# A change to a kernel

A Trainium2 kernel in raw Bass. Each change is traced through the code before it is run; then its result is given, and at the end why.

## The inputs

The reference program's inputs, by name, type and shape:

~~~text
x: float32 [8, 128, 512]
ctx_4096: float32 [8, 128, 512]
mask_1x1xSxS2_ff0: float32 [1, 1, 128, 128]
L0_xattn_Wq: float32 [512, 512]
L0_xattn_Wk: float32 [512, 128]
L0_xattn_Wv: float32 [512, 128]
L0_xattn_Wo: float32 [512, 512]
L0_ffn_W_base: float32 [512, 512]
L0_ffn_b_base: float32 [512]
L0_ffn_W_router: float32 [8, 512]
L0_ffn_A_stack: float32 [8, 16, 512]
L0_ffn_B_stack: float32 [8, 512, 16]
L1_xattn_Wq: float32 [512, 512]
L1_xattn_bq: float32 [512]
L1_xattn_Wk: float32 [512, 512]
L1_xattn_bk: float32 [512]
L1_xattn_Wv: float32 [512, 512]
L1_xattn_bv: float32 [512]
L1_xattn_interference: float32 [16, 4, 4]
L1_xattn_amp: float32 [1]
L1_xattn_Wo: float32 [512, 512]
L1_xattn_bo: float32 [512]
L1_ffn_W_base: float32 [512, 512]
L1_ffn_b_base: float32 [512]
L1_ffn_W_router: float32 [8, 512]
L1_ffn_b_router: float32 [8]
L1_ffn_lora_A: float32 [8, 512, 16]
L1_ffn_lora_B: float32 [8, 16, 512]
L2_ffn_w1: int32 [5504, 64]
L2_ffn_s1: float32 [11008]
L2_ffn_w2: int32 [5504, 64]
L2_ffn_s2: float32 [11008]
L2_ffn_w3: int32 [5504, 64]
L2_ffn_s3: float32 [11008]
L3_xattn_q_proj_w: float32 [4096, 512]
L3_xattn_k_proj_w: float32 [1024, 512]
L3_xattn_v_proj_w: float32 [1024, 512]
L3_xattn_o_proj_w: float32 [512, 4096]
L3_xattn_q_norm_w: float32 [128]
L3_xattn_k_norm_w: float32 [128]
L3_ffn_route_w: float32 [8, 512]
L3_ffn_A: float32 [8, 16, 512]
L3_ffn_Bw: float32 [8, 512, 16]
~~~

## The kernel

This version passes the check below. Parts that the changes do not touch are left out, as marked.

~~~python
from contextlib import ExitStack
import numpy as np
import concourse.bass as bass
from concourse import mybir
from concourse.alu_op_type import AluOpType as ALU
ACT = mybir.ActivationFunctionType
AX = mybir.AxisListType
F32 = mybir.dt.float32
F32R = mybir.dt.float32r
F16 = mybir.dt.float16
BF16 = mybir.dt.bfloat16
I32 = mybir.dt.int32
U32 = mybir.dt.uint32
P = 128
B = 8
D = 512
KC = D // P
TOK = B * P
HALF = TOK // 2
HB = B // 2
EPS = 1e-5
EXPERTS, RANK = 8, 16
# ... lines 23 to 30 left out
        ins = nc.tensor.matmul(out, stationary[s], moving[m], start=first and n == 0, stop=last and n == 2)
    return ins
def fp(ap):
    return ap.bitcast(F32)
class NormTransposed:
    def __init__(self, nc, c, t, ctx, xnT, ring):
        def sb(name, shape):
            return ctx.enter_context(nc.sbuf_tensor(t + name, shape, F32))
        self.nc, self.c, self.xnT, self.ring = nc, c, xnT, ring
        self.stats, self.mv = sb("stats", [P, B, 6]), sb("mv", [P, B, 2])
        self.var, self.rstd, self.shift = sb("var", [P, B]), sb("rstd", [P, B]), sb("shift", [P, B])
        self.stats_done, self.mv_done, self.var_ready = c.sem(t + "stats_done"), c.sem(t + "mv_done"), c.sem(t + "var_ready")
        self.rstd_ready = c.sem(t + "rstd_ready")
        self.shift_ready = c.sem(t + "shift_ready")
        self.even_ready, self.odd_ready = c.sem(t + "even_ready"), c.sem(t + "odd_ready")
        self.full = c.sem(t + "xnT_full")
        self.high, self.low = c.sem(t + "xnT_high"), c.sem(t + "xnT_low")
# ... lines 48 to 51 left out
        for half in range(2):
# ... lines 53 to 84 left out
    def on_scalar(self, act):
        nc = self.nc
        def normalised(b):
# ... lines 88 to 90 left out
            nc.scalar.activation(self.ring[b % 3], self.c.x[:, b, :], ACT.Identity, scale=self.rstd[:, b:b + 1],
                                 bias=self.shift[:, b:b + 1]).then_inc(self.even_ready, 1)
# ... lines 93 to 99 left out
        for half in range(2):
# ... lines 101 to 112 left out
def store_output(nc, c, d):
    with ExitStack() as ctx:
        stored = c.sem("out_stored")
        block = ctx.enter_context(nc.Block())
# ... lines 117 to 122 left out
def constants():
# ... lines 124 to 131 left out
    a[:, TRI:TRI + 64] = np.tril(np.ones((8, 8))).reshape(-1)
    a[:, RECK:RECK + 8] = 1.0 / np.arange(1, 9)
    return a
class Place:
    def __init__(self, base, names):
        self.base, self.names = base, names
# ... lines 138 to 154 stand in the diff
    own_kv = layer == 1
    SG = 4 if own_kv else 2
    HEADS = 4 * SG
    DV = P // HEADS
    VW = 3 * DV + 1
# ... lines 160 to 166 stand in the diff
            return ctx.enter_context(nc.sbuf_tensor(t + name, shape, dt))
        def pair(name, shape, dt=F32R):
            return sb(name + "_hi", shape, dt), sb(name + "_lo", shape, dt)
        def sem(name):
            return c.sem(t + name)
        xnT = pair("xnT", [P, KC, TOK])
        if not own_kv:
            with nc.sbuf_tensor(t + "ctx_raw", [P, KC, TOK], F32) as ctx_raw:
                pass
# ... lines 176 to 182 stand in the diff
            wo_raw = sb("wo_raw", [P, D])
            w_nat = sb("w_nat", [P, 3, D])
            inter_raw, inter = sb("inter_raw", [P, KC, 4]), sb("inter", [P, KC, 4])
            amp = sb("amp", [P, 1])
            bias_raw, bias = sb("bias_raw", [P, KC, 3]), sb("bias", [P, 3])
# ... lines 188 to 198 stand in the diff
        once_loaded = sem("once_loaded")
        wq_loaded = sem("wq_loaded")
# ... lines 201 to 203 left out
        wq_split, wo_split = sem("wq_split"), sem("wo_split")
# ... lines 205 to 208 left out
        m_full = sem("m_full")
        m_high = sem("m_high")
        m_free = sem("m_free")
        bias_taken = sem("bias_taken")
# ... lines 213 to 217 left out
        max_ready = sem("max_ready")
# ... lines 219 to 222 left out
        pv_done = sem("pv_done")
        o_step = sem("o_step")
# ... lines 225 to 249 stand in the diff
        ctx_high, ctx_low = sem("ctx_high"), sem("ctx_low")
# ... lines 251 to 257 stand in the diff
                    sp.dma_start(w_nat[:, :, :], d["L1_wqkv"][bass.ds(g, 1)].rearrange("a p w n -> (a p) w n")).then_inc(wq_loaded, 16)
                else:
                    sp.dma_start(wq_raw, d["L0_wq"][bass.ds(g, 1)].rearrange("a p k n -> (a p) k n")).then_inc(wq_loaded, 16)
            def load_wo(g):
                sp.dma_start(wo_raw[:, :], d[f"L{layer}_wo"][bass.ds(g, 1)].rearrange("a p n -> (a p) n")).then_inc(wo_loaded, 16)
            if own_kv:
# ... lines 264 to 277 left out
            if not own_kv:
                sp.wait_ge(kv_split, 2)
            load_wo(0)
            def load_next(g, turn):
                if own_kv:
                    sp.wait_ge(m_free, turn.tile("fb") + 3)
                else:
                    sp.wait_ge(wq_split, g)
                load_wq(g)
# ... lines 287 to 295 stand in the diff
                    c.ones[:, 0:1].unsqueeze(2).broadcast_to([P, raw.shape[1], raw.shape[2]])
                nc.gpsimd.tensor_tensor(parts[0], raw, one, ALU.mult).then_inc(split_high, 1)
                pool.wait_ge(split_high, highs + 1)
                nc.gpsimd.tensor_tensor(parts[1], raw, fp(parts[0]), ALU.subtract).then_inc(done, 1)
            def value_parts(g, turn, half):
                pool.wait_ge(m_free, turn.tile(f"v{half}") + 3)
                for u in range(HB):
                    b = half * HB + u
                    rest = v_rest[:, b, :].rearrange("p (h e) -> p h e", h=HEADS)
                    one = c.ones[:, 0:1].unsqueeze(2).broadcast_to([P, HEADS, DV])
                    nc.gpsimd.tensor_tensor(v_aug[:, b, :, DV:2 * DV], rest, one, ALU.mult).then_inc(v2_ready, 1)
                for u in range(HB):
                    b = half * HB + u
                    rest = v_rest[:, b, :].rearrange("p (h e) -> p h e", h=HEADS)
                    pool.wait_ge(v2_ready, (g if own_kv else 0) * B + (b + 1))
                    nc.gpsimd.tensor_tensor(v_aug[:, b, :, 2 * DV:3 * DV], rest, v_aug[:, b, :, DV:2 * DV],
                                            ALU.subtract).then_inc(v3_ready, 1)
            def masked_copies(g, turn, name, items):
                out, masks = (qT, MASKG) if name[0] == "q" else (kTm, MASKM)
                r, cols = int(name[0] == "k"), slice(int(name[1]) * HALF, (int(name[1]) + 1) * HALF)
                pool.wait_ge(m_free, turn.tile(name) + 3)
                if items is not None:
                    pool.wait_ge(s_full, items)
                each = c.consts[:, masks:masks + 4].unsqueeze(2).broadcast_to([P, 4, HALF])
                for part, done in ((0, masking), (1, masked)):
                    nc.gpsimd.tensor_tensor(out[part][:, :, cols], fp(temp[part][:, r, :]).unsqueeze(1).broadcast_to([P, 4, HALF]), each,
# ... lines 322 to 343 stand in the diff
                pool.wait_ge(constants_set, 2)
            nc.gpsimd.memset(v_aug[:, :, :, VW - 1:VW], 1.0).then_inc(ones_set, 1)
            norm.on_gpsimd(pool)
            pool.sem_inc(masked, 2)
            if own_kv:
                masked_copies(0, Turn(None), "q0", None)
                masked_copies(0, Turn(None), "k0", None)
                value_parts(0, Turn(None), 0)
                pool.wait_ge(bias_loaded, 16)
                pool.wait_ge(norm.low, B)
                for b in range(B):
                    nc.gpsimd.tensor_tensor(c.x[:, b, :], c.x[:, b, :], out_bias[:, :], ALU.add).then_inc(bias_added, 1)
            else:
                pool.wait_ge(once_loaded, 16)
                split(wkv_raw[:, 0:KC, :], whole(wk), 0, kv_split)
                split(wkv_raw[:, KC:2 * KC, :], whole(wv), 1, kv_split)
                pool.wait_ge(wq_loaded, 16)
# ... lines 361 to 370 stand in the diff
                return turn.bank(name)
            def tile(g, turn, name):
                if name in ("fq", "fk", "fv"):
                    nth = ("fq", "fk", "fv").index(name)
                    if nth == 0:
                        pe.wait_ge(folded, g + 1)
                        pe.wait_ge(wq_loaded, g * 16 + 16)
                    bank = take(turn, name)
# ... lines 379 to 381 left out
                elif name == "fb":
# ... lines 383 to 386 left out
                elif name[0] in "qk":
# ... lines 388 to 394 left out
                    bank = take(turn, name)
                    for k in range(KC):
                        ins = split_passes(nc, bank[:, :], [x[:, k, :] for x in w],
                                           [x[:, k, half * HALF:(half + 1) * HALF] for x in rhs], k == 0, k == KC - 1)
                else:
                    half = int(name[1])
                    if own_kv and half == 0:
                        pe.wait_ge(m_free, turn.tile("fv") + 3)
                    bank = take(turn, name)
                    for u in range(HB):
                        cols = slice((half * HB + u) * P, (half * HB + u + 1) * P)
                        for k in range(KC):
# ... lines 407 to 414 stand in the diff
                            half = n // (N // 2)
                            if own_kv:
                                pe.wait_ge(masked, g * 4 + (2 * half + 4))
# ... lines 418 to 424 stand in the diff
                        tok = slice(b * P, (b + 1) * P)
                        keys_of = slice(0, 4) if own_kv else slice(4 * s, 4 * s + 4)
# ... lines 427 to 440 stand in the diff
                        if s == 0:
                            pe.wait_ge(o_free, g * B + (b + 1))
                        if i == 0:
                            pe.wait_ge(ones_set, 1)
                        if i in (0, N // 2):
                            half = i // (N // 2)
                            pe.wait_ge(v3_ready, g * B + (half + 1) * HB if own_kv else B)
# ... lines 448 to 468 stand in the diff
                        tile(g, turn, name)
                    if more:
                        for name in early_at.get(n, []):
                            tile(g + 1, turn, name)
            if not own_kv:
                pe.wait_ge(consts_loaded, 16)
            norm.on_tensor(pe)
            if not own_kv:
                pe.wait_ge(ctx_low, KC)
# ... lines 478 to 495 stand in the diff
                bank = turn.bank(name)
                if name == "fb":
                    return
                act.wait_ge(m_full, turn.tile(name) + 1)
                if name[0] == "f":
                    w = {"fq": wq, "fk": wk, "fv": wv}[name]
                    nc.scalar.activation(w[0][:, :, :], bank[:, :].rearrange("p (k n) -> p k n", k=KC), ACT.Copy,
                                         scale=SCALE if name == "fq" else 1.0).then_inc(m_high, 1)
                elif name[0] in "qk" and own_kv:
                    if name == "q0":
                        act.wait_ge(m_free, turn.tile("fb") + 3)
# ... lines 507 to 509 left out
                    nc.scalar.activation(temp[0][:, col, :], bank[:, :], ACT.Identity, bias=bias[:, col:col + 1]).then_inc(m_high, 1)
                elif name[0] == "q":
                    half = int(name[1])
                    nc.scalar.activation(qT[0][:, 0, half * HALF:(half + 1) * HALF], bank[:, :], ACT.Copy, scale=SCALE).then_inc(m_high, 1)
                else:
                    for u in range(HB):
                        src = bank[:, u * P:(u + 1) * P]
                        out = v_aug[:, int(name[1]) * HB + u, :, 0:DV]
                        if own_kv:
                            src = src.rearrange("p (h e m) -> p h m e", h=4, m=4)
                            out = out.rearrange("p (h m) e -> p h m e", h=4)
                        else:
# ... lines 522 to 544 stand in the diff
                    for name in late_at.get(n, []):
                        tile(g, turn, name)
                    if more:
                        for name in early_at.get(n, []):
                            tile(g + 1, turn, name)
            act.sem_inc(p_ready, 2)
            norm.on_scalar(act)
            if not own_kv:
                act.wait_ge(ctx_loaded, 16 * KC)
                for k in range(KC):
                    nc.scalar.copy(c.ctxT[0][:, k, :], ctx_raw[:, k, :]).then_inc(ctx_high, 1)
                act.wait_ge(consts_loaded, 16)
            for name in once + early:
                if name in once and name[0] == "k":
# ... lines 559 to 576 stand in the diff
                nc.vector.tensor_tensor(fold[:, :].rearrange("p (e j) -> p e j", j=4),
                                        c.consts[:, BLOCK4:BLOCK4 + P].rearrange("p (e j) -> p e j", j=4),
                                        inter[:, bass.ds(g, 1), :].broadcast_to([P, P // 4, 4]), ALU.mult).then_inc(fold_step, 1)
                dve.wait_ge(fold_step, g + 1)
                nc.vector.tensor_tensor(fold[:, :], fold[:, :], c.ident, ALU.add).then_inc(folded, 1)
            def tile(g, turn, name):
                bank = turn.bank(name)
                if name == "fb":
                    dve.wait_ge(m_full, turn.tile(name) + 1)
                    nc.vector.tensor_scalar(bias[:, 0:1], bank[:, 0:1], SCALE, None, ALU.mult).then_inc(bias_scaled, 1)
                    nc.vector.tensor_copy(bias[:, 1:3], bank[:, 1:3]).then_inc(m_free, 1)
# ... lines 588 to 597 left out
                        dve.wait_ge(m_free, turn.tile("fb") + 3)
# ... lines 599 to 601 left out
                elif name[0] == "q":
                    cols = slice(int(name[1]) * HALF, (int(name[1]) + 1) * HALF)
                    nc.vector.scalar_tensor_tensor(qT[1][:, 0, cols], bank[:, :], SCALE, fp(qT[0][:, 0, cols]),
                                                   ALU.mult, ALU.subtract).then_inc(m_free, 1)
                else:
                    for u in range(HB):
                        b = int(name[1]) * HB + u
                        src = bank[:, u * P:(u + 1) * P]
                        first, out = v_aug[:, b, :, 0:DV], v_rest[:, b, :]
                        if own_kv:
                            src = src.rearrange("p (h e m) -> p h m e", h=4, m=4)
                            first = first.rearrange("p (h m) e -> p h m e", h=4)
                            out = out.rearrange("p (h m e) -> p h m e", h=4, m=4)
                        else:
                            src = src.rearrange("p (h e) -> p h e", h=HEADS)
# ... lines 617 to 644 stand in the diff
                        nc.vector.tensor_reduce(o_raw[:, r, :].rearrange("p (h e) -> p h e", h=HEADS),
                                                sums[:, :, 0:3 * DV].rearrange("p h (s e) -> p h e s", s=3), AX.X, ALU.add).then_inc(o_step, 1)
                        nc.vector.reciprocal(o_inv[:, r, :].unsqueeze(2), sums[:, :, 3 * DV:VW]).then_inc(o_step, 1)
                        dve.wait_ge(o_step, g * 2 * B + (2 * b + 2))
                        if own_kv:
# ... lines 650 to 652 left out
                        else:
                            out = o_sb[:, r, :].rearrange("p (h e) -> p h e", h=HEADS)
# ... lines 655 to 674 stand in the diff
            norm.stats_on_vector(dve, None if own_kv else x_loaded)
            norm.parts_on_vector(dve)
            if not own_kv:
                for k in range(KC):
                    dve.wait_ge(ctx_high, k + 1)
                    nc.vector.tensor_tensor(c.ctxT[1][:, k, :], ctx_raw[:, k, :], fp(c.ctxT[0][:, k, :]), ALU.subtract).then_inc(ctx_low, 1)
                dve.wait_ge(consts_loaded, 16)
            if own_kv:
# ... lines 683 to 686 left out
            for name in once + early:
                if name in once and name[0] == "k":
# ... lines 689 to 697 stand in the diff
    def __call__(self, ins):
        ins.then_inc(self.sem, 1)
        self.n += 1
        self.eng.wait_ge(self.sem, self.base + self.n)
def moe_ffn(nc, c, d, layer):
    W = HB
    base = layer != 3
    t = f"f{layer}_"
    NA = LR + EXPERTS
    STEPS = {0: 12, 1: 9, 3: 6}[layer]
    with ExitStack() as ctx:
        def sb(name, shape, dt=F32):
            return ctx.enter_context(nc.sbuf_tensor(t + name, shape, dt))
        def pair(name, shape, dt=F32R):
            return sb(name + "_hi", shape, dt), sb(name + "_lo", shape, dt)
# ... lines 713 to 715 left out
        ring = sb("ring", [P, 3, D])
# ... lines 717 to 720 left out
        if base:
# ... lines 722 to 724 left out
            bias = sb("bias", [P, D])
        router_bias = sb("router_bias", [P, EXPERTS])
        logits, top, comb = sb("logits", [P, W, EXPERTS]), sb("top", [P, W, EXPERTS]), sb("comb", [P, W, EXPERTS])
        index, index_f = sb("index", [P, W, EXPERTS], U32), sb("index_f", [P, W, EXPERTS])
# ... lines 729 to 746 left out
        block = ctx.enter_context(nc.Block())
# ... lines 748 to 757 left out
        def _(pool):
            norm.on_gpsimd(pool)
            for i in range(2):
                pool.wait_ge(w_loaded[i], 16)
                one = c.ones[:, 0:1].unsqueeze(2).broadcast_to([P, KC, NA]) if i == 0 else c.ones[:, 0:1].broadcast_to([P, D])
# ... lines 763 to 894 left out
        def sb(name, shape, dt=F32):
            return ctx.enter_context(nc.sbuf_tensor(t + name, shape, dt))
        def pair(name, shape, dt=F32R):
            return sb(name + "_hi", shape, dt), sb(name + "_lo", shape, dt)
# ... lines 899 to 901 left out
        ring = sb("ring", [P, 3, D])
# ... lines 903 to 905 left out
        minus_max, sums, inv = sb("minus_max", [P, W]), sb("sums", [P, W]), sb("inv", [P, W])
        prob = sb("prob", [P, W, P])
        pT = pair("pT", [P, W, P])
        loaded = [sem(f"loaded{b}") for b in range(B)]
        cx_high, cx_low = sem("cx_high"), sem("cx_low")
        s_full, max_ready, p_ready, inv_ready = sem("s_full"), sem("max_ready"), sem("p_ready"), sem("inv_ready")
        pT_full, pT_high, pT_low = sem("pT_full"), sem("pT_high"), sem("pT_low")
        out_full, added = sem("out_full"), sem("added")
        block = ctx.enter_context(nc.Block())
# ... lines 915 to 984 left out
        def sb(name, shape, dt=F32):
            return ctx.enter_context(nc.sbuf_tensor(t + name, shape, dt))
        def pair(name, shape, dt=F32R):
            return sb(name + "_hi", shape, dt), sb(name + "_lo", shape, dt)
# ... lines 989 to 1011 left out
        block = ctx.enter_context(nc.Block())
# ... lines 1013 to 1075 left out
            def high(ch, w):
                act.wait_ge(weight_ready, ch * 3 + (w + 1))
                nc.scalar.copy(parts[w][0][:, :], weight[:, w, :]).then_inc(w_high if w < 2 else w2_high, 1)
# ... lines 1079 to 1138 left out
def wide_head_attention(nc, c, d):
    G, H = 8, 4
    t = "a3_"
    N = B
    TICKS = N + 5
    RING = 4
    LATE = {0: ["q4", "Q3"], 1: ["q5", "Q4"], 2: ["q6", "Q5"], 3: ["q7", "Q6"], 4: ["Q7"]}
    EARLY = {7: ["kv0"], 8: ["kv1", "kv2"], 9: ["kv3", "K0", "q0"], 10: ["K1", "K2", "q1", "Q0"],
             11: ["K3", "q2", "Q1"], 12: ["q3", "Q2"]}
    early = [x for n in sorted(EARLY) for x in EARLY[n]]
    body = []
# ... lines 1150 to 1159 left out
        def __init__(self, g, last=False):
            first = g is None
            names = early if first else [x for x in body if x not in early] if last else body
            def place(f):
                return Place(0 if first else g * len(f(body)) + len(f(early)), f(names))
            self.tile, self.high, self.squared = place(list), place(by_act), place(squared)
            self.bank_shift = RING - len(early) % RING if first else 0
            self.slot_shift = RING - len(squared(early)) % RING if first else 0
            self.names = names
        def bank(self, name):
            return M[(self.names.index(name) + self.bank_shift) % RING]
        def slot(self, name):
            return (squared(self.names).index(name) + self.slot_shift) % RING
    S, PT, OB, M = c.bank[0:2], c.bank[2], c.bank[3], c.bank[4:8]
    with ExitStack() as ctx:
        def sb(name, shape, dt=F32):
            return ctx.enter_context(nc.sbuf_tensor(t + name, shape, dt))
        def pair(name, shape, dt=F32R):
            return sb(name + "_hi", shape, dt), sb(name + "_lo", shape, dt)
# ... lines 1179 to 1182 left out
        wq, wo = pair("wq", [P, KC, H * P]), pair("wo", [P, H * D])
# ... lines 1184 to 1189 left out
        qT = pair("qT", [P, H, TOK])
# ... lines 1191 to 1193 left out
        minus_max, sums, inv = sb("minus_max", [P, 3, H]), sb("sums", [P, 3, H]), sb("inv", [P, 3, H])
        prob = sb("prob", [P, 3, H, P])
        pT = pair("pT", [P, HALF])
        oT = pair("oT", [P, H, P])
# ... lines 1198 to 1202 left out
        m_full = sem("m_full")
        m_high = sem("m_high")
        m_free = sem("m_free")
# ... lines 1206 to 1211 left out
        max_ready, exp_ready, inv_ready = sem("max_ready"), sem("exp_ready"), sem("inv_ready")
# ... lines 1213 to 1218 left out
        block = ctx.enter_context(nc.Block())
# ... lines 1220 to 1242 left out
            def split(g, slab, piece):
                first, pieces, nth = {"wkv": (0, 2, 1), "wq": (2, 4, 2), "wo": (6, 4, 3)}[slab]
                cols = slice(piece * D, (piece + 1) * D)
                if piece == 0:
                    pool.wait_ge(raw_loaded, g * 48 + nth * 16)
                high, low = (x[:, cols] for x in flat[slab])
                nc.gpsimd.tensor_tensor(high, raw[:, cols], c.ones[:, 0:1].broadcast_to([P, D]), ALU.mult).then_inc(raw_high, 1)
                pool.wait_ge(raw_high, g * 10 + (first + piece + 1))
                ins = nc.gpsimd.tensor_tensor(low, raw[:, cols], fp(high), ALU.subtract)
                if piece == pieces - 1:
                    ins.then_inc(raw_split, 1)
# ... lines 1254 to 1377 left out
            def tile(w, name):
                bank, i = w.bank(name), int(name[-1])
                act.wait_ge(m_full, w.tile(name) + 1)
                if name[0] == "q":
                    for h in range(H):
                        ins = nc.scalar.activation(q_tok[:, i % 2, h, :], bank[:, h * P:(h + 1) * P], ACT.Square,
                                                   accum_out=sum_sq[:, w.slot(name), h:h + 1])
                    ins.then_inc(squares_summed, 1)
                elif name[0] == "k":
                    for u in range(2):
                        ins = nc.scalar.activation(k_tok[:, 2 * i + u, :], bank[:, 2 * u * P:(2 * u + 1) * P], ACT.Square, scale=P ** -0.5,
                                                   accum_out=sum_sq[:, w.slot(name), u:u + 1])
                    ins.then_inc(squares_summed, 1)
                elif name[0] == "Q":
                    nc.scalar.activation(qT[0][:, :, i * P:(i + 1) * P], bank[:, :].rearrange("p (h n) -> p h n", h=H), ACT.Copy,
                                         scale=norms[:, 0:1]).then_inc(m_high, 1)
                else:
                    nc.scalar.activation(kT[0][:, 2 * i * P:2 * (i + 1) * P], bank[:, 0:2 * P], ACT.Copy,
                                         scale=norms[:, 1:2]).then_inc(m_high, 1)
# ... lines 1397 to 1433 left out
        def _(dve):
            def tile(w, name):
                bank, i = w.bank(name), int(name[-1])
                if name[0] in "kq":
                    dve.wait_ge(factor_ready, w.squared(name) + 1)
                    slot = w.slot(name)
                if name[0] == "q":
                    nc.vector.tensor_tensor(q_tok[:, i % 2, :, :], bank[:, :].rearrange("p (h n) -> p h n", h=H),
                                            factor[:, slot, :].unsqueeze(2).broadcast_to([P, H, P]), ALU.mult).then_inc(m_free, 1)
                elif name[0] == "k":
                    both = bank[:, :].rearrange("p (b n) -> p b n", b=2)
                    nc.vector.tensor_copy(held_v[:, 2 * i:2 * i + 2, :], both[:, :, P:2 * P]).then_inc(v_held, 1)
                    nc.vector.tensor_tensor(k_tok[:, 2 * i:2 * i + 2, :], both[:, :, 0:P],
                                            factor[:, slot, 0:2].unsqueeze(2).broadcast_to([P, 2, P]), ALU.mult).then_inc(m_free, 1)
                elif name[0] == "Q":
                    tok = slice(i * P, (i + 1) * P)
                    dve.wait_ge(m_high, w.high(name) + 1)
                    nc.vector.scalar_tensor_tensor(qT[1][:, :, tok], bank[:, :].rearrange("p (h n) -> p h n", h=H), norms[:, 0:1],
                                                   fp(qT[0][:, :, tok]), ALU.mult, ALU.subtract).then_inc(m_free, 1)
                else:
                    cols = slice(2 * i * P, 2 * (i + 1) * P)
                    dve.wait_ge(m_high, w.high(name) + 1)
                    nc.vector.scalar_tensor_tensor(kT[1][:, cols], bank[:, 0:2 * P], norms[:, 1:2], fp(kT[0][:, cols]),
                                                   ALU.mult, ALU.subtract).then_inc(m_free, 1)
# ... lines 1458 to 1508 left out
def build(nc, d):
    with ExitStack() as ctx:
        c = Chip()
        in_use = []
        def new_semaphore(name):
            in_use.append(nc.alloc_semaphore(name))
# ... lines 1515 to 1518 left out
            nc.all_engine_barrier()
        c.sem = new_semaphore
# ... lines 1521 to 1528 stand in the diff
            lambda: small_head_attention(nc, c, d, 0),
            lambda: moe_ffn(nc, c, d, 0),
# ... lines 1531 to 1541 left out
def layouts(a):
# ... lines 1543 to 1546 left out
    ctx = f["ctx_4096"]
# ... lines 1548 to 1589 left out
    wq = f["L3_xattn_q_proj_w"].reshape(8, 4 * P, KC, P).transpose(0, 3, 2, 1)
# ... lines 1591 to 1606 left out
~~~

## The check

Each version is built for the chip and then run in the instruction-level simulator with its race detector on. The run must end, and the outputs must be finite and agree with the reference within bounds. A version can fail by a data race, a semaphore race, a deadlock, NaN or inf, wrong values, a read of memory that it has not written, or a refusal by the build. The simulator fills memory that was never written with NaN and refuses most reads of bytes that still belong to an earlier tile.

## Change 1, to the kernel above

~~~diff
--- before.py
+++ after.py
@@ -138,17 +138,27 @@
     def __call__(self, name):
         return self.base + self.names.index(name)
 class Tiles:
-    def __init__(self, banks, ahead, body, g, last=False):
-        self.banks, self.ahead, self.body, self.g = banks, ahead, body, g
-        self.names = ahead if g is None else [x for x in body if x not in ahead] if last else body
+    def __init__(self, banks, ahead, body, g, first=False, last=False, carried=(), tail=()):
+        self.banks, self.ahead, self.body, self.carried = banks, ahead, body, carried
+        self.g, self.first = g, first
+        self.names = body
+        if g is None:
+            self.names = ahead
+        if first:
+            self.names = [x for x in body if x not in carried]
+        if last:
+            self.names = [x for x in body if x not in ahead] + list(tail)
         self.tile = self.place(lambda name: True)
+    def counts(self, kind):
+        names, ahead, body, carried = ([x for x in y if kind(x)] for y in (self.names, self.ahead, self.body, self.carried))
+        return names, len(body), 0 if self.g is None else len(ahead) if self.first else len(ahead) - len(carried)
     def place(self, kind):
-        names, ahead, body = ([x for x in y if kind(x)] for y in (self.names, self.ahead, self.body))
-        return Place(0 if self.g is None else self.g * len(body) + len(ahead), names)
+        names, each, base = self.counts(kind)
+        return Place(base if self.g is None else self.g * each + base, names)
     def slot(self, name, ring, kind=lambda name: True):
-        names, ahead, body = ([x for x in y if kind(x)] for y in (self.names, self.ahead, self.body))
-        assert len(body) % ring == 0
-        return (names.index(name) + (-len(ahead) % ring if self.g is None else 0)) % ring
+        names, each, base = self.counts(kind)
+        assert each % ring == 0
+        return (base + names.index(name)) % ring
     def bank(self, name):
         return self.banks[self.slot(name, len(self.banks))]
 def small_head_attention(nc, c, d, layer):
@@ -160,7 +170,7 @@
     MASKS = 4 if own_kv else 8
     SCALE = (8 if own_kv else 16) ** -0.5
     N = B * SG
-    TICKS = N + 7
+    TICKS = N + 8
     t = f"a{layer}_"
     with ExitStack() as ctx:
         def sb(name, shape, dt=F32):
@@ -176,7 +186,8 @@
         kTm = pair("kTm", [P, MASKS, TOK])
         qT = pair("qT", [P, 4 if own_kv else 1, TOK])
         wq, wk, wv, wo = pair("wq", [P, KC, P]), pair("wk", [P, KC, P]), pair("wv", [P, KC, P]), pair("wo", [P, D])
-        temp = pair("temp", [P, 2, HALF])
+        if own_kv:
+            temp = pair("temp", [P, 2, HALF])
         if own_kv:
             bias_o = sb("bias_o", [P, 1])
             out_bias = sb("out_bias", [P, D])
@@ -188,11 +199,12 @@
             fold = sb("fold", [P, P])
         else:
             wkv_raw = sb("wkv_raw", [P, 2 * KC, P])
+            temp = qT[0], qT[1]
             wq_raw, wo_raw = wkv_raw[:, 0:KC, :], wkv_raw[:, KC:2 * KC, :].rearrange("p k n -> p (k n)")
         v_aug = sb("v_aug", [P, B, HEADS, VW], BF16)
         v_rest = sb("v_rest", [P, B, P])
-        minus_max = sb("minus_max", [P, 3, 4])
-        prob = sb("prob", [P, 3, HALF])
+        minus_max = sb("minus_max", [P, 4, 4])
+        prob = sb("prob", [P, 4, HALF])
         pT = pair("pT", [P, 2, HALF], F16)
         o_raw, o_inv, o_sb = sb("o_raw", [P, 2, P]), sb("o_inv", [P, 2, HEADS]), sb("o_sb", [P, 2, P])
         oT = pair("oT", [P, 2, P])
@@ -225,25 +237,40 @@
         o_free = sem("o_free")
         S, PT, OB, M = c.bank[0:2], c.bank[2:4], c.bank[4:6], c.bank[6:8]
         def ends(n):
-            return n // SG if 0 <= n < N and n % SG == SG - 1 else None
+            return n % SG == SG - 1
+        def under_way(n, g):
+            return n < N and (n >= 0 or g is not FIRST)
+        def name_of(kind, b):
+            return f"{kind}{b}" if b >= 0 else f"{kind}{b + B} before"
         if own_kv:
-            early_at = {20: ["fq"], 21: ["fk"], 22: ["fv"], 23: ["fb", "q0"], 26: ["k0"], 33: ["v0"]}
+            early_at = {17: ["fq"], 18: ["fk"], 19: ["fv"], 20: ["fb", "q0"], 22: ["k0"], 26: ["v0"]}
             late_at = {0: ["q1"], 1: ["k1"], 2: ["v1"]}
         else:
-            early_at, late_at = {11: ["q0"]}, {0: ["q1"]}
-        FOLD_AT = 19
+            early_at, late_at = {10: ["q0"]}, {0: ["q1"]}
+        FOLD_AT, BIAS_AT = 16, 7
         once = [] if own_kv else ["k0", "k1", "v0", "v1"]
         early = [x for n in sorted(early_at) for x in early_at[n]]
-        body = []
+        body, tail = [], []
         for n in range(TICKS):
-            body += [f"t{ends(n - 5)}"] if ends(n - 5) is not None else []
-            body += [f"o{ends(n - 6)}"] if ends(n - 6) is not None else []
+            for kind, lag in (("t", 6), ("o", 7)):
+                if n < N and ends(n - lag):
+                    body.append(name_of(kind, (n - lag) // SG))
+                if n >= N and n - lag < N and ends(n - lag):
+                    tail.append(name_of(kind, (n - lag) // SG))
             body += late_at.get(n, []) + early_at.get(n, [])
+        carried = [x for x in body if x.endswith("before")]
+        FIRST = 0
         class Turn(Tiles):
-            def __init__(self, g, last=False):
-                super().__init__(M, once + early, body, g, last)
+            def __init__(self, g, first=False, last=False):
+                super().__init__(M, once + early, body, g, first, last, carried, tail)
                 self.high = self.place(lambda x: x[0] != "o" and x != "fb")
                 self.masks = self.place(lambda x: x[0] in "qk")
+        def passes(eng, one):
+            one(FIRST, Turn(0, first=True), Turn(None), True)
+            one(1, Turn(1), Turn(0, first=True), True)
+            with eng.Fori(2, KC - 1) as g:
+                one(g, Turn(g), Turn(g - 1), True)
+            one(KC - 1, Turn(KC - 1, last=True), Turn(KC - 2), False)
         x_loaded = [sem("x0_loaded"), sem("x1_loaded")]
         consts_loaded, ctx_loaded = sem("consts_loaded"), sem("ctx_loaded")
         constants_set = sem("constants_set")
@@ -251,7 +278,7 @@
         bias_loaded, bias_added = sem("bias_loaded"), sem("bias_added")
         norm = NormTransposed(nc, c, t + "norm_", ctx, xnT, [prob[:, i, :] for i in range(3)])
         block = ctx.enter_context(nc.Block())
-        @block.sync
+        block.sync
         def _(sp):
             def load_wq(g):
                 if own_kv:
@@ -287,9 +314,10 @@
                 sp.wait_ge(wo_split, g)
                 load_wo(g)
             load_next(1, Turn(None))
-            with sp.Fori(2, KC) as g:
+            load_next(2, Turn(0, first=True))
+            with sp.Fori(3, KC) as g:
                 load_next(g, Turn(g - 2))
-        @block.gpsimd
+        block.gpsimd
         def _(pool):
             def split(raw, parts, highs, done):
                 one = c.ones[:, 0:1].broadcast_to([P, raw.shape[1]]) if raw.ndim == 2 else \
@@ -322,22 +350,27 @@
                                             ALU.mult).then_inc(done, 1)
             def whole(w):
                 return [x[:, :, :] for x in w]
-            def one_pass(g, turn, more):
+            def split_wo(g, turn, highs):
                 pool.wait_ge(wo_loaded, g * 16 + 16)
-                pool.wait_ge(m_free, turn.tile.base + 2)
-                split(wo_raw[:, :], [x[:, :] for x in wo], g if own_kv else g * 2 + 3, wo_split)
+                if g is not FIRST:
+                    pool.wait_ge(m_free, turn.tile(name_of("o", -1)) + 3)
+                split(wo_raw[:, :], [x[:, :] for x in wo], highs, wo_split)
+            def one_pass(g, turn, before, more):
                 if own_kv:
                     masked_copies(g, turn, "q1", g * N + 1)
+                    split_wo(g, turn, g)
                     masked_copies(g, turn, "k1", g * N + 1)
                     value_parts(g, turn, 1)
                     if more:
                         masked_copies(g + 1, turn, "q0", g * N + N // 2)
                         masked_copies(g + 1, turn, "k0", g * N + N // 2)
                         value_parts(g + 1, turn, 0)
-                elif more:
-                    pool.wait_ge(wq_loaded, g * 16 + 32)
-                    pool.wait_ge(m_free, turn.tile("q1") + 3)
-                    split(wq_raw, whole(wq), g * 2 + 4, wq_split)
+                else:
+                    if more:
+                        pool.wait_ge(wq_loaded, g * 16 + 32)
+                        pool.wait_ge(m_free, turn.tile("q1") + 3)
+                        split(wq_raw, whole(wq), g * 2 + 3, wq_split)
+                    split_wo(g, turn, g * 2 + (4 if more else 3))
             if not own_kv:
                 nc.gpsimd.memset(c.minus_half[:, :], -0.5).then_inc(constants_set, 1)
                 nc.gpsimd.memset(c.ones[:, :], 1.0).then_inc(constants_set, 1)
@@ -361,10 +394,8 @@
                 split(wq_raw, whole(wq), 2, wq_split)
                 value_parts(0, Turn(None), 0)
                 value_parts(0, Turn(None), 1)
-            with pool.Fori(0, KC - 1) as g:
-                one_pass(g, Turn(g), True)
-            one_pass(KC - 1, Turn(KC - 1, True), False)
-        @block.tensor
+            passes(pool, one_pass)
+        block.tensor
         def _(pe):
             def take(turn, name):
                 pe.wait_ge(m_free, turn.tile(name) + 1)
@@ -407,8 +438,8 @@
                             ins = split_passes(nc, bank[:, u * P:(u + 1) * P], [x[:, k, cols] for x in c.ctxT],
                                                [x[:, k, :] for x in wv], k == 0, k == KC - 1)
                 ins.then_inc(m_full, 1)
-            def items(g, turn, more):
-                for n in range(TICKS):
+            def items(g, turn, before, more):
+                for n in range(N if more else TICKS):
                     if n < N:
                         b, s = n // SG, n % SG
                         if n in (0, N // 2):
@@ -418,7 +449,7 @@
                             elif half == 0:
                                 pe.wait_ge(mask_high, 2)
                                 pe.wait_ge(mask_low, 2)
-                                pe.wait_ge(m_free, turn.tile.base + 2)
+                                pe.wait_ge(m_free, before.tile("q0") + 3)
                             else:
                                 pe.wait_ge(m_free, turn.tile("q1") + 3)
                         pe.wait_ge(p_ready, g * N + (n + 1))
@@ -427,14 +458,14 @@
                         split_passes(nc, S[n % 2][:, :].rearrange("p (a t) -> p a t", a=4),
                                      [x[:, s if own_kv else 0, tok] for x in qT], [x[:, keys_of, tok] for x in kTm],
                                      True, True).then_inc(s_full, 1)
-                    if 0 <= n - 2 < N:
+                    if under_way(n - 2, g):
                         i = n - 2
                         pe.wait_ge(p_ready, g * N + (i + 3))
                         pe.wait_ge(pT_low, g * N + (i + 1))
                         for h in range(4):
-                            ins = nc.tensor.transpose(PT[i % 2][:, h * P:(h + 1) * P], prob[:, i % 3, h * P:(h + 1) * P], c.ident)
+                            ins = nc.tensor.transpose(PT[i % 2][:, h * P:(h + 1) * P], prob[:, i % 4, h * P:(h + 1) * P], c.ident)
                         ins.then_inc(pT_full, 1)
-                    if 0 <= n - 3 < N:
+                    if under_way(n - 3, g):
                         i = n - 3
                         b, s = i // SG, i % SG
                         pe.wait_ge(pT_low, g * N + (i + 3))
@@ -448,21 +479,21 @@
                         for h in range(4):
                             head = 4 * s + h
                             out = OB[b % 2][:, head * VW:(head + 1) * VW]
-                            nc.tensor.matmul(out, pT[0][:, i % 2, h * P:(h + 1) * P], v_aug[:, b, head, :], start=True, stop=False)
-                            ins = nc.tensor.matmul(out, pT[1][:, i % 2, h * P:(h + 1) * P], v_aug[:, b, head, :],
+                            nc.tensor.matmul(out, pT[0][:, i % 2, h * P:(h + 1) * P], v_aug[:, b % B, head, :], start=True, stop=False)
+                            ins = nc.tensor.matmul(out, pT[1][:, i % 2, h * P:(h + 1) * P], v_aug[:, b % B, head, :],
                                                    start=False, stop=True)
                         ins.then_inc(pv_done, 1)
-                    if ends(n - 5) is not None:
-                        b = ends(n - 5)
-                        bank = take(turn, f"t{b}")
+                    if under_way(n - 6, g) and ends(n - 6):
+                        b = (n - 6) // SG
+                        bank = take(turn, name_of("t", b))
                         pe.wait_ge(o_free, g * B + (b + 3))
                         nc.tensor.transpose(bank[:, 0:P], o_sb[:, b % 2, :], c.ident).then_inc(m_full, 1)
-                    if ends(n - 6) is not None:
-                        b = ends(n - 6)
-                        bank = take(turn, f"o{b}")
+                    if under_way(n - 7, g) and ends(n - 7):
+                        b = (n - 7) // SG
+                        bank = take(turn, name_of("o", b))
                         if b == 0:
                             pe.wait_ge(wo_split, g + 1)
-                        pe.wait_ge(m_free, turn.tile(f"t{b}") + 3)
+                        pe.wait_ge(m_free, turn.tile(name_of("t", b)) + 3)
                         split_passes(nc, bank[:, :], [x[:, b % 2, :] for x in oT], [x[:, :] for x in wo],
                                      True, True).then_inc(m_full, 1)
                     for name in late_at.get(n, []):
@@ -478,18 +509,17 @@
                 pe.wait_ge(kv_split, 2)
             for name in once + early:
                 tile(0, Turn(None), name)
-            with pe.Fori(0, KC - 1) as g:
-                items(g, Turn(g), True)
-            items(KC - 1, Turn(KC - 1, True), False)
-        @block.scalar
+            passes(pe, items)
+        block.scalar
         def _(act):
             def once_keys(name):
                 half = int(name[1])
+                cols = slice(half * HALF, (half + 1) * HALF)
                 act.wait_ge(m_full, Turn(None).tile(name) + 1)
-                nc.scalar.copy(temp[0][:, half, :], Turn(None).bank(name)[:, :]).then_inc(m_high, 1)
+                nc.scalar.copy(temp[0][:, 0, cols], Turn(None).bank(name)[:, :]).then_inc(m_high, 1)
                 act.wait_ge(m_high, half + 1)
                 for m in range(MASKS):
-                    ins = nc.scalar.activation(kTm[0][:, m, half * HALF:(half + 1) * HALF], fp(temp[0][:, half, :]), ACT.Copy,
+                    ins = nc.scalar.activation(kTm[0][:, m, half * HALF:(half + 1) * HALF], fp(temp[0][:, 0, cols]), ACT.Copy,
                                                scale=c.consts[:, MASK16 + m:MASK16 + m + 1])
                 ins.then_inc(mask_high, 1)
             def tile(g, turn, name):
@@ -522,23 +552,23 @@
                             src = src.rearrange("p (h e) -> p h e", h=HEADS)
                         ins = nc.scalar.copy(out, src)
                     ins.then_inc(m_high, 1)
-            def items(g, turn, more):
-                for n in range(TICKS):
-                    if 0 <= n - 2 < N:
+            def items(g, turn, before, more):
+                for n in range(N if more else TICKS):
+                    if under_way(n - 2, g):
                         act.wait_ge(pT_full, g * N + (n - 1))
                         nc.scalar.copy(pT[0][:, n % 2, :], PT[n % 2][:, :]).then_inc(pT_high, 1)
                     if n < N:
                         act.wait_ge(max_ready, g * N + (n + 1))
                         for h in range(4):
-                            ins = nc.scalar.activation(prob[:, n % 3, h * P:(h + 1) * P], S[n % 2][:, h * P:(h + 1) * P], ACT.Exp,
-                                                       bias=minus_max[:, n % 3, h:h + 1])
+                            ins = nc.scalar.activation(prob[:, n % 4, h * P:(h + 1) * P], S[n % 2][:, h * P:(h + 1) * P], ACT.Exp,
+                                                       bias=minus_max[:, n % 4, h:h + 1])
                         ins.then_inc(p_ready, 1)
-                    if ends(n - 5) is not None:
-                        b = ends(n - 5)
-                        act.wait_ge(m_full, turn.tile(f"t{b}") + 1)
-                        src = turn.bank(f"t{b}")[:, 0:P]
+                    if under_way(n - 6, g) and ends(n - 6):
+                        b = (n - 6) // SG
+                        act.wait_ge(m_full, turn.tile(name_of("t", b)) + 1)
+                        src = turn.bank(name_of("t", b))[:, 0:P]
                         if own_kv:
-                            act.wait_ge(bias_taken, g + 1)
+                            act.wait_ge(bias_taken, g + (1 if b >= 0 else 0))
                             nc.scalar.activation(oT[0][:, b % 2, :], src, ACT.Identity, bias=bias_o[:, 0:1]).then_inc(m_high, 1)
                         else:
                             nc.scalar.copy(oT[0][:, b % 2, :], src).then_inc(m_high, 1)
@@ -559,18 +589,17 @@
                     once_keys(name)
                 else:
                     tile(0, Turn(None), name)
-            with act.Fori(0, KC - 1) as g:
-                items(g, Turn(g), True)
-            items(KC - 1, Turn(KC - 1, True), False)
-        @block.vector
+            passes(act, items)
+        block.vector
         def _(dve):
             def once_keys(name):
                 half = int(name[1])
+                cols = slice(half * HALF, (half + 1) * HALF)
                 dve.wait_ge(m_high, half + 1)
-                nc.vector.tensor_tensor(temp[1][:, half, :], Turn(None).bank(name)[:, :], fp(temp[0][:, half, :]), ALU.subtract).then_inc(m_free, 1)
+                nc.vector.tensor_tensor(temp[1][:, 0, cols], Turn(None).bank(name)[:, :], fp(temp[0][:, 0, cols]), ALU.subtract).then_inc(m_free, 1)
                 dve.wait_ge(m_free, Turn(None).tile(name) + 3)
                 for m in range(MASKS):
-                    ins = nc.vector.tensor_scalar(kTm[1][:, m, half * HALF:(half + 1) * HALF], fp(temp[1][:, half, :]),
+                    ins = nc.vector.tensor_scalar(kTm[1][:, m, half * HALF:(half + 1) * HALF], fp(temp[1][:, 0, cols]),
                                                   c.consts[:, MASK16 + m:MASK16 + m + 1], None, ALU.mult)
                 ins.then_inc(mask_low, 1)
             def interference(g):
@@ -617,28 +646,28 @@
                             out = out.rearrange("p (h e) -> p h e", h=HEADS)
                         ins = nc.vector.tensor_tensor(out, src, first, ALU.subtract)
                     ins.then_inc(m_free, 1)
-            def items(g, turn, more):
-                if own_kv:
-                    nc.vector.tensor_copy(bias_o[:, 0:1], bias[:, 2:3]).then_inc(bias_taken, 1)
+            def items(g, turn, before, more):
                 late = []
-                for n in range(TICKS):
+                for n in range(N if more else TICKS):
                     if n < N:
                         dve.wait_ge(s_full, g * N + (n + 1))
                         scores = S[n % 2][:, :].rearrange("p (a t) -> p a t", a=4)
-                        nc.vector.tensor_reduce(minus_max[:, n % 3, :], scores, AX.X, ALU.max, negate=True).then_inc(max_ready, 1)
+                        nc.vector.tensor_reduce(minus_max[:, n % 4, :], scores, AX.X, ALU.max, negate=True).then_inc(max_ready, 1)
                     for chunk, name in late:
                         tile(chunk, turn, name)
+                    if own_kv and n == BIAS_AT:
+                        nc.vector.tensor_copy(bias_o[:, 0:1], bias[:, 2:3]).then_inc(bias_taken, 1)
                     late = [(g, x) for x in late_at.get(n, [])]
                     if more:
                         if own_kv and n == FOLD_AT:
                             interference(g + 1)
                         late += [(g + 1, x) for x in early_at.get(n, [])]
-                    if 0 <= n - 2 < N:
+                    if under_way(n - 2, g):
                         i = n - 2
                         dve.wait_ge(pT_high, g * N + (i + 1))
                         nc.vector.tensor_tensor(pT[1][:, i % 2, :], PT[i % 2][:, :], pT[0][:, i % 2, :], ALU.subtract).then_inc(pT_low, 1)
-                    if ends(n - 4) is not None:
-                        b = ends(n - 4)
+                    if under_way(n - 4, g) and ends(n - 4):
+                        b = (n - 4) // SG
                         r = b % 2
                         dve.wait_ge(pv_done, g * N + (n - 3))
                         sums = OB[r][:, 0:HEADS * VW].rearrange("p (h w) -> p h w", w=VW)
@@ -655,20 +684,22 @@
                             raw = o_raw[:, r, :].rearrange("p (h e) -> p h e", h=HEADS)
                             inv = o_inv[:, r, :].unsqueeze(2).broadcast_to([P, HEADS, DV])
                         nc.vector.tensor_tensor(out, raw, inv, ALU.mult).then_inc(o_free, 1)
-                    if ends(n - 5) is not None:
-                        b = ends(n - 5)
-                        dve.wait_ge(m_high, turn.high(f"t{b}") + 1)
-                        src, hi, lo = turn.bank(f"t{b}")[:, 0:P], fp(oT[0][:, b % 2, :]), oT[1][:, b % 2, :]
+                    if under_way(n - 6, g) and ends(n - 6):
+                        b = (n - 6) // SG
+                        dve.wait_ge(m_high, turn.high(name_of("t", b)) + 1)
+                        if own_kv and b >= 0:
+                            dve.wait_ge(bias_taken, g + 1)
+                        src, hi, lo = turn.bank(name_of("t", b))[:, 0:P], fp(oT[0][:, b % 2, :]), oT[1][:, b % 2, :]
                         if own_kv:
                             nc.vector.scalar_tensor_tensor(lo, src, bias_o[:, 0:1], hi, ALU.add, ALU.subtract).then_inc(m_free, 1)
                         else:
                             nc.vector.tensor_tensor(lo, src, hi, ALU.subtract).then_inc(m_free, 1)
-                    if ends(n - 6) is not None:
-                        b = ends(n - 6)
+                    if under_way(n - 7, g) and ends(n - 7):
+                        b = (n - 7) // SG
                         if own_kv:
                             dve.wait_ge(bias_added, B)
-                        dve.wait_ge(m_full, turn.tile(f"o{b}") + 1)
-                        nc.vector.tensor_tensor(c.x[:, b, :], turn.bank(f"o{b}")[:, :], c.x[:, b, :], ALU.add).then_inc(m_free, 1)
+                        dve.wait_ge(m_full, turn.tile(name_of("o", b)) + 1)
+                        nc.vector.tensor_tensor(c.x[:, b % B, :], turn.bank(name_of("o", b))[:, :], c.x[:, b % B, :], ALU.add).then_inc(m_free, 1)
             dve.sem_inc(m_free, 2)
             dve.sem_inc(pT_low, 2)
             dve.sem_inc(o_free, 2)
@@ -689,9 +720,7 @@
                     once_keys(name)
                 else:
                     tile(0, Turn(None), name)
-            with dve.Fori(0, KC - 1) as g:
-                items(g, Turn(g), True)
-            items(KC - 1, Turn(KC - 1, True), False)
+            passes(dve, items)
 class Chain:
     def __init__(self, eng, sem, base):
         self.eng, self.sem, self.base, self.n = eng, sem, base, 0
@@ -1521,8 +1550,8 @@
         c.x = ctx.enter_context(nc.sbuf_tensor("x", [P, B, D], F32))
         c.ctxT = [ctx.enter_context(nc.sbuf_tensor(f"ctxT_{n}", [P, KC, TOK], F32R)) for n in ("hi", "lo")]
         c.consts = ctx.enter_context(nc.sbuf_tensor("consts_sb", [P, CONSTS], F32))
-        c.ones = ctx.enter_context(nc.sbuf_tensor("ones", [P, P], F32))
-        c.minus_half = ctx.enter_context(nc.sbuf_tensor("minus_half", [P, 40], F32))
+        c.ones = ctx.enter_context(nc.sbuf_tensor("ones", [P, 1], F32))
+        c.minus_half = ctx.enter_context(nc.sbuf_tensor("minus_half", [P, B], F32))
         c.ident = c.consts[:, IDENT:IDENT + P]
         c.bank = [ctx.enter_context(nc.psum_tensor(f"bank{n}", [P, HALF], F32)) for n in range(8)]
         steps = [
~~~

### Trace

1. The hunks, in order.
- `Tiles`: adds `first`, `carried`, `tail`; new bases and M-bank slots.
- `TICKS = N + 8`.
- `temp` is allocated only for `own_kv`; layer 0 aliases it to `qT`.
- `minus_max` and `prob` grow from 3 to 4 slots.
- New `ends`, `under_way`, `name_of`, `early_at`, `FOLD_AT, BIAS_AT`, `body`, `tail`, `passes`.
- `@block.sync` becomes `block.sync`.
- SP gains `load_next(2, Turn(0, first=True))`; `@block.gpsimd` becomes `block.gpsimd`.
- Pool: `split_wo` and a new split order; `split_high`, `wo_split`, `wq_split`, `m_free`.
- Pool calls `passes`; `@block.tensor` becomes `block.tensor`.
- PE `items`: passes overlap, slot `% 4`, lags 6 and 7, `b % B`.
- `@block.scalar` becomes `block.scalar`; `once_keys` uses `temp[0][:, 0, cols]`.
- ACT `items` to match; `bias_taken`.
- `@block.vector` becomes `block.vector`; `once_keys` on `temp[1]`.
- DVE `items`: the `bias_o` copy moves to tick 7.
- `c.ones` shrinks to `[P, 1]`, `c.minus_half` to `[P, B]`.

2. Do the five engine bodies still emit instructions? The added lines are `block.sync`, `block.gpsimd`, `block.tensor`, `block.scalar`, `block.vector`, each without `@`. Each is an expression that looks up an attribute and drops it. The following `def _(sp):` and its four siblings only bind the name `_`, each replacing the last. The function ends at `passes(dve, items)` inside the last body, and no printed line calls `_`. All five are affected, so `small_head_attention` allocates tensors and semaphores, opens `nc.Block()`, and emits nothing from its five bodies, for layer 0 and for layer 1.

3. What leaves with the bodies? Every wait and every increment of the function's own semaphores (`sem(name)` returns `c.sem(t + name)`): `m_full`, `m_free`, `s_full`, `x_loaded`, `consts_loaded`, `constants_set`, `ctx_high` and the rest. Both sides of each go together, so no instruction of these bodies remains to hang. `passes` is never called either. The lines between the functions, `body`, `tail` and `carried`, still run and are plain list building over `range(TICKS)`; they use `name_of` and `ends`, both defined above them.

4. Which shared tensors did layer 0 write?
- `c.ones` and `c.minus_half`: `nc.gpsimd.memset(c.minus_half[:, :], -0.5)` and `nc.gpsimd.memset(c.ones[:, :], 1.0)` stand under `if not own_kv:` in the Pool body.
- `c.ctxT`: `nc.scalar.copy(c.ctxT[0][:, k, :], ctx_raw[:, k, :])` and the DVE subtract into `c.ctxT[1]`.
- `c.x` and `c.consts`: `x_loaded` and `consts_loaded` are made in this function, and their waits (`norm.stats_on_vector(dve, None if own_kv else x_loaded)`, `pe.wait_ge(consts_loaded, 16)`) stand in its bodies. The loading DMAs themselves fall in lines 264 to 277, which are left out but lie inside the SP body.

`steps` begins with `small_head_attention(nc, c, d, 0)`, so none of these gets a write from the first step.

5. Who reads them first? The second step is `moe_ffn(nc, c, d, 0)`, which the diff does not touch. Its Pool body runs `norm.on_gpsimd(pool)` and then forms `one = c.ones[:, 0:1].unsqueeze(2).broadcast_to([P, KC, NA])` for `i == 0`. The instruction that takes `one` is in lines left out. A fully printed read stands in `wide_head_attention`: `nc.gpsimd.tensor_tensor(high, raw[:, cols], c.ones[:, 0:1].broadcast_to([P, D]), ALU.mult)`. The normalisation reads the activations through `nc.scalar.activation(self.ring[b % 3], self.c.x[:, b, :], ACT.Identity, ...)`. The only printed writer of `c.ones` is the memset of step 4, now dead. `c.ones` and `c.x` are allocated in `build` and live for the whole kernel, so their bytes belonged to no earlier tensor. They hold the NaN fill of never-written memory at the first read, on every schedule.

6. Where does that content go? NaN in `c.x` enters the norm statistics, `rstd`, `shift` and `xnT`. NaN in `c.ones` turns each `high = raw * one` into NaN, and `low = raw - high` with it, so weights split this way are NaN in both parts. The residual `c.x` carries it to `store_output`. The root event is the read of unwritten bytes; NaN in the output is its later effect.

7. Could the build stop earlier? The empty `nc.Block()` is new; the Trainium skill does not say how an empty block is treated, and nothing rests on it. The shrunken `c.ones`: every printed use is `c.ones[:, 0:1]` or `[:, :]`, which fits `[P, 1]`. Uses of `c.minus_half`, previously 40 wide, are left out. Space: `prob` grows by 512 × 4 = 2048 bytes per partition and `minus_max` by 16; `c.ones` gives back 508 and `c.minus_half` 128; layer 0 also drops `temp`, 2 × 2 × 512 × 4 = 8192 bytes. The full total cannot be formed from the printed lines.

8. The pipelining, briefly, as dead code. Layer 0: SG = 2, N = 16. The t tiles fall on odd `n - 6`: n = 1, 3, 5 give b = -3, -2, -1 and n = 7 to 15 give b = 0 to 4, 8 tiles. The o tiles fall on even n: n = 0 to 6 give b = -4 to -1, n = 8 to 14 give b = 0 to 3, 8 tiles. With q1 and q0, `body` has 18 names, even, so `assert each % ring == 0` would hold for two M banks. `carried` has 7 names and `once + early` has 5. The first pass has base 5 and 11 names, ending at 16; `Turn(1)` has base 18 + 5 − 7 = 16, which joins up.

9. Layer 1: N = 32, 8 t and 8 o tiles, 3 late and 6 early, 25 names by the printed lists. Recount: `early` is fq, fk, fv, fb, q0, k0, v0, which is 7, so `body` has 16 + 3 + 7 = 26 names and is even; the figure 25 was a miscount. `carried` holds t at n = 1, 5 and o at n = 2, 6, 4 names. The first pass spans 7 to 7 + 22 = 29, and `Turn(1)` starts at 26 + 7 − 4 = 29. The counters agree, yet none of this is emitted and it cannot alter the run.

10. Weighing. The certain fault is the loss of all five decorators: both small-head attention layers vanish, and with layer 0 go the writes of `c.ones`, `c.minus_half`, `c.ctxT` and the initial loads. Races and hangs from the new schedule cannot arise, since it is never issued. A build refusal from the empty block or a narrower constant is possible but not shown by printed lines. First in the run comes `moe_ffn` layer 0 reading `c.x` and `c.ones` that nothing wrote; NaN follows from it and would be the report if the read itself were let through. The forecast is a failure by a read of never-written memory.

Verdict before the run: it reads memory that it has not written, or goes out of bounds (chance of passing: 1 in 100).

### Result

The version read memory that it had not written, or went out of bounds.

~~~text
RuntimeError: Attempt to read data for sbuf tensor x (id: 6) accessed memory that's uninitialized
~~~

## Trying a fix

Steps 2, 4 and 5 found it: the message's `sbuf tensor x` is `c.x`, whose load left with the undecorated SP body; `id: 6` is only its identifier. All five bare `block.` lookups need their `@` back, since each engine's waits depend on the others' increments.

~~~diff
--- before.py
+++ after.py
@@ -279,5 +279,5 @@
         norm = NormTransposed(nc, c, t + "norm_", ctx, xnT, [prob[:, i, :] for i in range(3)])
         block = ctx.enter_context(nc.Block())
-        block.sync
+        @block.sync
         def _(sp):
             def load_wq(g):
@@ -318,5 +318,5 @@
             with sp.Fori(3, KC) as g:
                 load_next(g, Turn(g - 2))
-        block.gpsimd
+        @block.gpsimd
         def _(pool):
             def split(raw, parts, highs, done):
@@ -396,5 +396,5 @@
                 value_parts(0, Turn(None), 1)
             passes(pool, one_pass)
-        block.tensor
+        @block.tensor
         def _(pe):
             def take(turn, name):
@@ -511,5 +511,5 @@
                 tile(0, Turn(None), name)
             passes(pe, items)
-        block.scalar
+        @block.scalar
         def _(act):
             def once_keys(name):
@@ -591,5 +591,5 @@
                     tile(0, Turn(None), name)
             passes(act, items)
-        block.vector
+        @block.vector
         def _(dve):
             def once_keys(name):
~~~

The decorators register the bodies again, so the loads and the memsets are issued. The overlapped schedule now runs for the first time. Its tile bases join at 16 and 29, `split_high` steps agree, and the `qT` alias is guarded by the bank waits. Left-out waits, uses of the narrower `c.minus_half` and the space for the larger `prob` stay open, but the printed counts favour a pass. Chance of passing: 85 in 100.

The patched version was refused by the build.

~~~text
ValueError: 't4 before' is not in list
  line 512, in _: passes(pe, items)
  line 270, in passes: one(1, Turn(1), Turn(0, first=True), True)
  line 496, in items: pe.wait_ge(m_free, turn.tile(name_of("t", b)) + 3)
  line 139, in __call__: return self.base + self.names.index(name)
~~~

### A second try, on top of the first

The first cause was right; the unwritten read no longer shows, and the build now reaches a fault the empty bodies hid. In layer 0, `SG` is 2 and `N` 16. PE puts the transpose of b = 4 at tick 2·4 + 1 + 6 = 15, inside its own pass, and the projection one tick later, at tick 0 of the next. There `(0 - 7) // 2` gives -4, so the wait asks `Turn(1)` for `t4 before`, while the name is `t4` in the earlier turn. The change's move to lags 6 and 7 split this pair. The wait has to name the tile in `before`, which `passes` already hands over. Layer 1 pairs ticks 29 and 30, then 1 and 2, and never splits. Every other printed `name_of` lookup is for the tick's own tile or for `o7 before`, which `body` holds.

~~~diff
--- before.py
+++ after.py
@@ -494,5 +494,8 @@
                         if b == 0:
                             pe.wait_ge(wo_split, g + 1)
-                        pe.wait_ge(m_free, turn.tile(name_of("t", b)) + 3)
+                        if n == 0:
+                            pe.wait_ge(m_free, before.tile(name_of("t", b + B)) + 3)
+                        else:
+                            pe.wait_ge(m_free, turn.tile(name_of("t", b)) + 3)
                         split_passes(nc, bank[:, :], [x[:, b % 2, :] for x in oT], [x[:, :] for x in wo],
                                      True, True).then_inc(m_full, 1)
~~~

In pass 1 the wait becomes 5 + 10 + 3 = 18, one tile below base 16, exactly the release of `t4`. DVE makes that release at its tick 15 and needs nothing from PE after it, so no cycle arises. Later passes follow by 18 a pass. The build can still meet a left-out use of narrowed `c.minus_half`, or the run a race in lines left out; the printed waits otherwise agree. Chance of passing: 86 in 100.

The patched version passed the check.

The run confirms that both attention layers now build and that the kernel's outputs agree with the reference; it was not run on a chip. The patch cures both faults, gives up no overlap and adds no order: the `n == 0` branch waits for the release that the projection needs. "The overlapped schedule now runs for the first time" was wrong for the first try, whose build was refused. That refusal came before any run, so "the unwritten read no longer shows" was no evidence for the first cause; only the last run is. Which left-out DMA fills `c.x` remains unshown, as do the spare bytes.

## Why change 1 failed

The rule that decides the first fault comes from the code: a body is traced only when its decorator registers it. Without `@`, the attribute lookup is discarded and the `def _` below it is never called. Before the change the five decorators registered these bodies. The reader that the simulator stopped is likely the normalisation in `moe_ffn(nc, c, d, 0)`.

The empty bodies hid a second fault. Its rule is that a `Turn` can place by name only the tiles in its own `names`, so a wait that looks up by name a tile of the pass before has to go through that pass's `Turn`. Before the change each pass ran all its `TICKS`, so a transpose and its projection always shared one `Turn`. Ending a pass at `N` while using lags 6 and 7 put the boundary between them in layer 0. With lags 5 and 6 an odd tick would have held the projection, and no pair would straddle that boundary.

A chip would be harmed by the first fault too: the code shows two attention layers missing, and `c.x` would be read from SBUF bytes that the kernel never filled (not run). The second fault yields no program at all.

The trace in hindsight. Step 2 decided it, and steps 4 and 5 carried it to `c.x`. Step 9's "6 early, 25 names" is false, as the step itself corrects: there are 7 early names and 26 in `body`. The other counts in steps 7 to 9 hold on recount.

Step 4 placed the load of `x` in left-out lines, and step 5 had no printed reader of it in `moe_ffn`. The first run confirms only that `x` was unwritten.

That run settles step 7's doubts: neither the empty block nor the narrower constants stopped the build. The patched version shows that the narrower constants also serve the attention bodies. Step 6's NaN path was not run, since the read was refused.

Step 8 listed b = -4 for the o tiles against -3 for the t tiles, but treated the bodies as dead code and checked only the ring assertion and that the bases join. It did not follow the projection's wait for its own transpose.

To carry over. When a diff to a raw Bass kernel touches the lines above the engine bodies, check that each `def _(...)` still carries its `@block.<engine>`, and if one does not, list the shared tensors that body wrote and find their next reader. Name lookups inside a body that is never called go untested, so trace them at each tick where a pass handles a tile carried over from the pass before, the first tick included.
